# A change to a kernel

A Trainium2 kernel in raw Bass. Each change is traced through the code before it is run; then its result is given, and at the end why.

## The inputs

From the reference program:

~~~python
kernel_name = 'mk_adaln_attn_ffn_d1_seqx_r8_ce6c6a'
~~~

The reference program's inputs, by name, type and shape:

~~~text
x: float32 [32, 32, 512]
itok_B_0_15: int32 [32]
itok_B_78_3631: int32 [32]
L0_cond_weights: float32 [16, 32, 32]
L0_attn_Wq: float32 [512, 4096]
L0_attn_bq: float32 [4096]
L0_attn_Wk: float32 [512, 4096]
L0_attn_bk: float32 [4096]
L0_attn_Wv: float32 [512, 4096]
L0_attn_bv: float32 [4096]
L0_attn_Wo: float32 [4096, 512]
L0_attn_bo: float32 [512]
L0_attn_gq: float32 [4096]
L0_attn_gk: float32 [4096]
L0_cond2_log_dt: float32 [32]
L0_cond2_C: float32 [32, 64, 2]
L0_cond2_log_A_real: float32 [32, 64]
L0_cond2_A_imag: float32 [32, 64]
L0_cond2_D: float32 [32]
L0_ffn_gate: float32 [8, 16]
L0_ffn_kernel: float32 [512, 512]
L0_ffn_bias: float32 [512]
L0_ffn_lora_A: float32 [16, 32, 512]
L0_ffn_lora_B: float32 [16, 512, 32]
L0_ffn_lora_A_shared: float32 [32, 512]
L0_ffn_lora_B_shared: float32 [512, 32]
~~~

## The kernel

This version passes the check below. Parts that the changes do not touch are left out, as marked.

~~~python
import itertools
from contextlib import ExitStack
import concourse.bass as bass
from concourse import mybir
F32 = mybir.dt.float32
F32R = mybir.dt.float32r
I32 = mybir.dt.int32
ALU = mybir.AluOpType
ACT = mybir.ActivationFunctionType
AX_X = mybir.AxisListType.X
P = 128
BATCH, SEQ, FEAT = 32, 32, 512
TOK = BATCH * SEQ
HEADS, HD = 32, 128
INNER = HEADS * HD
KC = FEAT // P
G = TOK // P
MIX_ORDER = (0, 4, 1, 5, 2, 3, 6, 7)
BPG = P // SEQ
MIXF_ACT = (1, 3, 5, 7)
HALF = TOK // 2
QUAD = 4
NQ = HEADS // QUAD
OCT = 8
PAIR_BANK = (2, 4, 0, 6)
PV_BANK = (2, 3, 4, 5)
# ... lines 27 to 32 stand in the diff
NSTATE = 64
CL, CA = 32, FEAT // 32
PADL = P + FEAT
RMS_EPS = 1e-6
PI = 3.141592653589793
C1 = 6.28125
C2 = 0.0019350051879882812
# ... lines 40 to 48 left out
def build_program(nc, x, cond_idx, lengths, cond_w, wq, bq, wk, bk, wv, bv, wo, bo, gq, gk,
# ... lines 50 to 52 left out
    with ctx:
        def sb(name, shape, dt=F32, scope=ctx):
            return scope.enter_context(nc.sbuf_tensor(name, shape, dt))
        def sem(name):
            return ctx.enter_context(nc.semaphore(name))
        def overlay(*lots):
            made = []
            for n, lot in enumerate(lots):
                scope = ctx if n == len(lots) - 1 else ExitStack()
                made.append([sb(name, shape, dt, scope) for name, shape, dt in lot])
                if scope is not ctx:
                    scope.close()
            return made
        psum = ctx.enter_context(nc.psum_tensor("psum", [P, 8 * 512], F32))
        def bank(n, width=512):
            return psum[:, n * 512:n * 512 + width]
        ident = sb("ident", [P, P])
# ... lines 70 to 90 left out
        (toep1,), (at_hi0, at_lo0), (mix_hi, mix_lo) = overlay(
            [("toep1", [P, 16, 512], F32)],
            [("at_hi0", [P, OCT, HALF], F32R), ("at_lo0", [P, OCT, HALF], F32R)],
            [("mix_hi", [P, KC, TOK], F32R), ("mix_lo", [P, KC, TOK], F32R)])
        ((mix_w, cond_nat, cond_i, cond_f, cond_no, onehot, prm_nat), (b_sum, _, a_sum, gated),
         (toep0,), (ax_hi, ax_lo), (scores,)) = overlay(
            [("mix_w", [P, G, P], F32), ("cond_nat", [P, 32 * 32], F32),
             ("cond_i", [NCOND, BATCH], I32), ("cond_f", [P, BPG, BATCH], F32), ("cond_no", [P, 1], F32),
             ("onehot", [P, BPG, BATCH], F32),
             ("prm_nat", [32, 10, P], F32),
             ],
            [("b_sum", [P, G, KC, RANK], F32), gap(20), ("a_sum", [P, G, P], F32), ("gated", [P, KC * G * RANK], F32)],
            [("toep0", [P, 16, 512], F32)],
            [("ax_hi", [P, G, P], F32R), ("ax_lo", [P, G, P], F32R)],
            [("scores", [P, HEADS, G, 32], F32)])
        (mix_f,), (wv_raw,), (p_blocks,), (x2p,) = overlay(
# ... lines 107 to 117 stand in the diff
        bo_rows = turns[:].rearrange("p a b -> p (a b)")
        ((_, x_nat),
         (_, wo_raw_a, _, wo_raw_b),
         (_, rr0, _, rr1, _, rr2, _, rr3),
         (_, ang, expo, mult, quarter, quarter_pi),
         (_, la_nat, lb_nat),
# ... lines 124 to 129 left out
         (acc, at_lo1, wo_lo_a, wo_hi_a, wo_lo_b, wo_hi_b, _, at_hi1, _)) = overlay(
            [gap(76), ("x_nat", [P, G, FEAT], F32)],
            [gap(32), ("wo_raw_a", [P, QUAD, FEAT], F32), gap(8), ("wo_raw_b", [P, QUAD, FEAT], F32)],
# ... lines 133 to 135 left out
            [gap(96), ("la_nat", [P, NLORA, P], F32), ("lb_nat", [P, KC, NLORA, RANK], F32)],
            [gap(96), ("a_turn", [P, G, KC, RANK], F32), ("b_turn", [P, G, KC, 32], F32)],
            [gap(64), ("ffn_raw", [P, KC, FEAT], F32)],
            [("t_hi", [P, KC, TOK], F32R), ("t_lo", [P, KC, TOK], F32R)] +
# ... lines 140 to 143 left out
            [("v_sb", [P, 4, HG, 512], F32)],
            [gap(104), ("b_lo", [P, G // 2, FEAT], F32R)],
            [gap(16), ("y_lo", [P, KC, BATCH, SEQ], F32R), gap(4), ("fb_rows", [P, FEAT], F32), ("mask", [P, FEAT], F32),
             ("b_hi", [P, G // 2, FEAT], F32R), ("y_t", [P, KC, BATCH, SEQ], F32), ("ffn_lo", [P, KC, FEAT], F32R),
             ("ffn_hi", [P, KC, FEAT], F32R), ("y_hi", [P, KC, BATCH, SEQ], F32R), ("a_all", [P, KC, G, 2 * RANK], F32),
             ("b_all", [P, G // 2, FEAT], F32)],
            [("acc", [P, G, FEAT], F32), ("at_lo1", [P, OCT, HALF], F32R),
             ("wo_lo_a", [P, QUAD, FEAT], F32R), ("wo_hi_a", [P, QUAD, FEAT], F32R),
             ("wo_lo_b", [P, QUAD, FEAT], F32R), ("wo_hi_b", [P, QUAD, FEAT], F32R), gap(16),
# ... lines 153 to 174 left out
        x_in = [sem(f"x_in{n}") for n in range(4)]
# ... lines 176 to 198 left out
        bo_in, acc_in, acc_set = sem("bo_in"), [sem("acc_in0"), sem("acc_in1")], sem("acc_set")
# ... lines 200 to 206 left out
        wohi_ok, wolo_ok, wo_half = sem("wohi_ok"), sem("wolo_ok"), sem("wo_half")
        pv_mm, ahi_ok, alo_ok = sem("pv_mm"), sem("ahi_ok"), sem("alo_ok")
        wo_mm, acc_ok = sem("wo_mm"), sem("acc_ok")
        blocks_zero, soft, e_ok, p_ok = sem("blocks_zero"), sem("soft"), sem("e_ok"), sem("p_ok")
        toep_in0, toep_in1, ffn_in, bias_in = (sem(n) for n in ("toep_in0", "toep_in1", "ffn_in", "bias_in"))
        la_in, lb_in, gate_in, las_in, lbs_in = (sem(n) for n in ("la_in", "lb_in", "gate_in", "las_in", "lbs_in"))
# ... lines 213 to 218 stand in the diff
        turn_mm, yt_ok = sem("turn_mm"), sem("yt_ok")
        out_mm, out_ok = sem("out_mm"), sem("out_ok")
        out_dma = [sem("out_dma0"), sem("out_dma1")]
        x_rows = x.rearrange("(g p) f -> p g f", p=P)
        out_rows = out.rearrange("(g p) f -> g p f", p=P)
        wqk_cols = [w.rearrange("(c p) n -> p c n", p=P) for w in (wq, wk)]
# ... lines 225 to 234 left out
            n = dims[-1][1]
            dims[-1] = [-1, n]
            return bass.AP(ap.tensor, ap.offset + n - 1, dims)
        def quadrant(b):
            return slice(32 * b, 32 * b + 32)
        block = ctx.enter_context(nc.Block())
# ... lines 241 to 247 stand in the diff
            load_x(2)
            def load_qk(h, slot):
                for m in range(2):
                    sp.dma_start(w_raw[slot][:, 2 - 2 * m:4 - 2 * m, :].rearrange("p b (c n) -> p (b c) n", n=HD),
                                 wqk_cols[m][:, :, bass.ds(h * HD, HD)]).then_inc(w_in[slot], 16)
            load_qk(0, 0)
# ... lines 254 to 257 left out
            sp.dma_start(len_row_i[:], bass.AP(lengths.tensor, 0, [[0, BPG], [1, BATCH], [1, 1]])).then_inc(misc_in, 16)
# ... lines 259 to 263 left out
            sp.dma_start(lbs_nat[:], lora_bs.rearrange("(c p) r -> p c r", p=P)).then_inc(lbs_in, 16)
            for q in range(4):
                sp.dma_start(las_nat[quadrant(q)], lora_as.rearrange("r (c q f) -> q r c f", q=4, f=32)[q]).then_inc(las_in, 16)
# ... lines 267 to 270 left out
            for c in range(KC):
                sp.dma_start(a_scr[:, c, :, 0:RANK], repeat(las_t[:, c, :], 1, G)).then_inc(shared_out, 16)
            for q in range(4):
                sp.dma_start(bs_scr.rearrange("r (c q o) -> q r c o", q=4, o=32)[q], lbs_t[quadrant(q)]).then_inc(shared_out, 16)
            sp.wait_ge(kzero_ok, 1)
            sp.dma_start(kpad[:, FEAT:], kzero[:, :]).then_inc(kpad_out, 16)
# ... lines 277 to 280 left out
            def load_v(t, block):
                cols = (2 * t + block // 2) * 512
                k = slice(2 * (block % 2), 2 * (block % 2) + 2)
                sp.dma_start(wv_raw[:, block], wv_cols[:, k, cols:cols + 512]).then_inc(wv_in[block], 16)
            def spill(t, part, done, groups=slice(0, HG)):
                sp.dma_start(v_scr[t, :, part, 512 * groups.start:512 * groups.stop],
                             v_sb[:, part, groups, :].rearrange("p g n -> p (g n)")).then_inc(done, 16)
            def load_o(m, part):
                quad = 2 * GROUP_ORDER[m] + part
                tile = (wo_raw_a, wo_raw_b)[part]
                sp.dma_start(tile[:], wo_rows[:, quad * QUAD:quad * QUAD + QUAD, :]).then_inc(wo_in[part], 16)
            def load_unit(n):
                group, half = UNITS[n]
                sp.wait_ge(pv_mm, OCT * n)
                sp.dma_start(v_sb[:, 0:2].rearrange("p b g n -> p b (g n)"),
                             v_scr[group, :, 2 * half:2 * half + 2]).then_inc(vu_in, 16)
# ... lines 297 to 299 left out
            for t in range(3):
# ... lines 301 to 318 left out
                for pair in range(2):
                    sp.wait_ge(vc21_ok, 2 * t + pair + 1)
                    spill(t, V_K1, vk1_out[pair], slice(2 * pair, 2 * pair + 2))
            sp.wait_ge(vp_mm, 2 * 25)
            load_o(0, 0)
            sp.wait_ge(vp_mm, 2 * 27)
            load_o(0, 1)
            sp.wait_ge(ang_ok, 1)
# ... lines 327 to 333 stand in the diff
                sp.wait_ge(done, 16 * 3)
            def next_weights(n):
                sp.wait_ge(wo_half, n + 1)
                load_o(n // 2 + 1, 0)
                sp.wait_ge(wo_mm, HG * n + HG)
                load_o(n // 2 + 1, 1)
            sp.wait_ge(kern_mm, 1)
            for c in range(KC):
                sp.dma_start(la_nat[quadrant(c)], lora_a[:, :, P * c:P * c + P].rearrange("n r f -> r n f")).then_inc(la_in, 16)
            for c in range(KC):
                sp.dma_start(lb_nat[:, c], lora_b.rearrange("n (c p) r -> c p n r", p=P)[c]).then_inc(lb_in, 16)
            sp.wait_ge(kern_d, 4)
            for q in range(4):
                sp.dma_start(kpad[8 * q:8 * q + 8, 0:FEAT].rearrange("h (a c) -> a h c", a=CA),
# ... lines 348 to 364 left out
            for c in range(KC):
                for q in range(4):
                    sp.dma_start(a_scr[quadrant(q), c, :, RANK:], a_turn[quadrant(c), :, q, :]).then_inc(lora_out, 16)
            for q in range(4):
                sp.dma_start(b_scr.rearrange("r g (c q o) -> q r (g c) o", q=4, o=32)[q],
                             b_turn[quadrant(q)].rearrange("r g c o -> r (g c) o")).then_inc(lora_out, 16)
# ... lines 371 to 373 left out
            for k in range(2):
                lo = 2 * RANK * k
                sp.dma_start(b_all[lo:lo + RANK], bass.AP(bs_scr.tensor, 0, [[FEAT, RANK], [0, G // 2], [1, FEAT]])).then_inc(b_in, 16)
                sp.dma_start(b_all[lo + RANK:lo + 2 * RANK], b_scr.rearrange("r (j k) o -> k r j o", k=2)[k]).then_inc(b_in, 16)
            sp.wait_ge(wo_mm, HG * 8)
            sp.dma_start(fb_rows[:], every_partition(ffn_b, FEAT)).then_inc(bias_in, 16)
            for g in range(G):
                sp.wait_ge(out_ok, g + 1)
                sp.dma_start(out_rows[g], o_stage[:, g % 2, :]).then_inc(out_dma[g % 2], 16)
# ... lines 383 to 385 left out
        def _(pool):
# ... lines 387 to 393 left out
            gp.memset(ident[:], 0.0).then_inc(const_ok, 1)
            pool.wait_ge(const_ok, 2)
            gp.affine_select(out=ident[:], in_=ident[:], compare_op=ALU.not_equal, fill=1.0, base=0,
                             pattern=[[-1, P]], channel_multiplier=1).then_inc(const_ok, 1)
            gp.memset(mix_w[:], 0.0).then_inc(blank_ok, 1)
            def combine(h, slot, count, early=False):
                def part(name):
# ... lines 401 to 407 left out
                gp.tensor_tensor(part("s1"), part("k1"), part("k2"), ALU.add).then_inc(done, 1)
                gp.tensor_tensor(part("s3"), part("q1"), part("k1"), ALU.subtract).then_inc(done, 1)
                pool.wait_ge(done, base + 2)
                gp.tensor_tensor(part("s2"), part("s1"), part("q1"), ALU.subtract).then_inc(done, 1)
                pool.wait_ge(done, base + 3)
                gp.tensor_tensor(part("s4"), part("q2"), part("s2"), ALU.subtract).then_inc(done, 1)
            def token_sums(n):
                b11, b12, b21, b22 = (mix_f[:, chunks, HALF * i + P * n:HALF * i + P * n + P]
                                      for chunks in (slice(0, 2), slice(2, 4)) for i in range(2))
# ... lines 417 to 426 left out
            for part in range(2):
                src = prm_nat[:, 9, :].rearrange("h (n two) -> h n two", two=2)[:, :, part]
                gp.tensor_copy(prm_nat[:, 7 + part, :].rearrange("h (d n) -> h d n", d=2),
# ... lines 430 to 445 left out
            gp.memset(kzero[:], 0.0).then_inc(kzero_ok, 1)
            def exp_reduce(x, k, poly):
# ... lines 448 to 451 left out
                for part in (LN2_HI, LN2_LO):
                    step(gp.tensor_scalar(poly, k, -part, None, ALU.mult))
# ... lines 454 to 535 left out
            gp.iota(mult[:, 32:64], [[0, 2], [-32, 16]], base=FEAT - 32, channel_multiplier=0, allow_small_or_imprecise_dtypes=True)
# ... lines 537 to 547 left out
            def reduce_angles(a, b):
                k, an = turns[:, 0:b - a, :], ang[:, a:b, :]
                qt = repeat(quarter[:, a:b], 2, 32)
                pr = prod[:, 0:b - a, :]
# ... lines 552 to 556 left out
                for part in (C1, C2, C3):
                    step(gp.tensor_scalar(pr, k, -part, None, ALU.mult))
# ... lines 559 to 603 left out
            for cols, coeff in ((slice(32, 48), "ei"), (slice(48, 64), "er")):
                step(gp.tensor_tensor(ang[:, cols, :], ang[:, cols, :], expo[:, 32:48, :], ALU.mult))
                step(gp.tensor_tensor(ang[:, cols, :], ang[:, cols, :], repeat(sm(coeff), 1, 16), ALU.mult))
            gp.tensor_tensor(u_tab[:], ang[:, 32:48, :], ang[:, 48:64, :], ALU.add).then_inc(tab_ok, 1)
            pool.wait_ge(bo_in, 16)
            for half in (1, 0):
                pool.wait_ge(acc_in[half], 16)
                for g in range(HG * half, HG * half + HG):
                    gp.tensor_tensor(acc[:, g, :], acc[:, g, :], bo_rows, ALU.add).then_inc(acc_set, 1)
            def mix_lora(which):
                terms = [0]
                for n in range(NLORA):
# ... lines 616 to 620 left out
                    else:
                        weights = repeat(lb_nat[:, :, n:n + 1, :].rearrange("p c n r -> p c (n r)"), 1, G)
                        gates = repeat(repeat(gates, 2, RANK), 2, KC)
# ... lines 624 to 628 left out
                    else:
                        term = gated[:].rearrange("p (g c r) -> p g c r", g=G, c=KC)
# ... lines 631 to 637 left out
            for q in range(4):
                rows = slice(32 * q, 32 * q + CA)
# ... lines 640 to 643 left out
            pool.wait_ge(la_in, 16 * KC)
# ... lines 645 to 647 left out
            pool.wait_ge(lb_in, 16 * KC)
            mix_lora(1)
            pool.wait_ge(wo_mm, HG * 8)
            gp.iota(mask[:], [[1, FEAT]], base=0, channel_multiplier=0,
                    allow_small_or_imprecise_dtypes=True).then_inc(mask_ok, 1)
            pool.wait_ge(mask_ok, 1)
# ... lines 654 to 660 stand in the diff
            mm = nc.tensor.matmul
            def product3(out, terms, close=True, fresh=True):
                last = None
                for n, (lh, ll, rh, rl) in enumerate(terms):
                    mm(out, lh, rh, start=(fresh and n == 0), stop=False)
                    mm(out, lh, rl, start=False, stop=False)
                    last = mm(out, ll, rh, start=False, stop=(close and n == len(terms) - 1))
                return last
            def spin(n, tile, to):
                for _ in range(n):
                    mm(bank(to, P), tile, tile, start=True, stop=True)
# ... lines 672 to 676 left out
            for n in range(2):
                mm(bank(n), onehot[:].rearrange("n q b -> n (q b)"),
# ... lines 679 to 681 left out
            pe.wait_ge(mixw_ok, 2)
            for n, g in enumerate(MIX_ORDER):
                pe.wait_ge(x_in[g // 2], 16)
                if n >= 6:
                    pe.wait_ge(mixlo_ok, n - 5)
                    if n == 6:
# ... lines 688 to 694 stand in the diff
            pe.wait_ge(c_dup, 2)
            for n in range(9):
                last = nc.tensor.transpose(bank(1)[:, 32 * n:32 * n + 32], prm_nat[:, n, :], ident[0:32, 0:32])
            last.then_inc(prm_mm, 1)
            TOK1, TOK2 = slice(0, HALF), slice(HALF, TOK)
            K1, K2 = (0, 1), (2, 3)
            def product(n, block, slot, hi, lo, chunks, tok):
                last = None
                for i, c in enumerate(chunks):
                    wh = w_hi[slot][:, W[block], HD * i:HD * i + HD]
                    wl = w_lo[slot][:, W[block], HD * i:HD * i + HD]
                    mm(bank(n), wh, hi[:, c, tok], start=(i == 0), stop=False)
                    mm(bank(n), wh, lo[:, c, tok], start=False, stop=False)
                    last = mm(bank(n), wl, hi[:, c, tok], start=False, stop=(i == 1))
# ... lines 709 to 723 left out
            def head_scores(h, slot):
# ... lines 725 to 732 left out
                for g in range(G):
                    for b in range(BPG):
                        tok = slice(P * g + SEQ * b, P * g + SEQ * b + SEQ)
                        last = mm(bank(6)[quadrant(b), SEQ * g:SEQ * g + SEQ], qk_sb[:, slot, 0, tok],
# ... lines 737 to 770 left out
            def first_head(n, which, tok):
                last = None
                for c in range(KC):
# ... lines 774 to 776 left out
                    mm(bank(n), wh, mix_hi[:, c, tok], start=(c == 0), stop=False)
                    mm(bank(n), wh, mix_lo[:, c, tok], start=False, stop=False)
                    last = mm(bank(n), wl, mix_hi[:, c, tok], start=False, stop=(c == KC - 1))
# ... lines 780 to 792 left out
            VALUE = ((mix_hi, mix_lo, K1, 0), (mix_hi, mix_lo, K2, 0), (t_hi, t_lo, K2, 1), (t_hi, t_lo, K1, 0),
                     (mix_hi, mix_lo, K2, 1), (t_hi, t_lo, K1, 1), (t_hi, t_lo, K2, 0))
            def value_pair(t, j, pair):
                hi, lo, chunks, half = VALUE[j]
                slot = (7 * t + j) % 4
                b = PAIR_BANK[(14 * t + 2 * j + pair) % 4]
                for n in range(2):
                    g = HG * half + 2 * pair + n
# ... lines 801 to 841 left out
            def norm_sums():
                pe.wait_ge(k_sum, HEADS - 1)
                for b in range(BPG):
                    last = mm(bank(7, G * SEQ)[quadrant(b), :], ones[:, quadrant(b)],
                              sumsq[:, 1, :].rearrange("p (g b k) -> p b g k", g=G, b=BPG)[:, b], start=True, stop=True,
# ... lines 847 to 849 left out
                for g in range(G):
                    for b in range(BPG):
                        last = mm(bank(7)[quadrant(b), G * SEQ + g:G * SEQ + g + 1],
                                  sumsq[:, 0, P * g + SEQ * b:P * g + SEQ * b + SEQ],
# ... lines 854 to 857 left out
            def attend(n):
# ... lines 859 to 868 left out
                for u in range(OCT):
                    part = (1 if u < QUAD else 0) + (2 if n == 0 else 0)
                    cols = slice(HD * (u % QUAD), HD * (u % QUAD) + HD)
# ... lines 872 to 875 left out
                    for g in range(HG):
                        last = mm(bank(PV_BANK[u % 4])[:, P * g:P * g + P], v_sb[:, part, g, cols], p_blocks[:, u, g, :],
                                  start=True, stop=True)
                    last.then_inc(pv_mm, 1)
            def project_first(n):
# ... lines 881 to 883 left out
                for g in range(HG):
                    if n == 0:
                        pe.wait_ge(vc21_ok, 8)
                    else:
                        pe.wait_ge(acc_ok, HG * (n - 1) + g + 1)
                    tok = slice(P * g, P * g + P)
                    for h in range(QUAD):
                        mm(bank(O_BANK[g]), at_hi[:, h, tok], wo_hi_a[:, h, :], start=(h == 0), stop=False)
                        mm(bank(O_BANK[g]), at_hi[:, h, tok], wo_lo_a[:, h, :], start=False, stop=False)
                        last = mm(bank(O_BANK[g]), at_lo[:, h, tok], wo_hi_a[:, h, :], start=False, stop=False)
                last.then_inc(wo_half, 1)
            def project_second(n, g):
# ... lines 896 to 898 left out
                tok = slice(P * g, P * g + P)
                for h in range(QUAD):
                    mm(bank(O_BANK[g]), at_hi[:, QUAD + h, tok], wo_hi_b[:, h, :], start=False, stop=False)
                    mm(bank(O_BANK[g]), at_hi[:, QUAD + h, tok], wo_lo_b[:, h, :], start=False, stop=False)
                    last = mm(bank(O_BANK[g]), at_lo[:, QUAD + h, tok], wo_hi_b[:, h, :], start=False, stop=(h == QUAD - 1))
                last.then_inc(wo_mm, 1)
            def kern():
                pe.wait_ge(tab_ok, 1)
                pe.wait_ge(alo_ok, OCT)
                for h in range(SEQ):
                    i, q = h // 4, h % 4
                    last = mm(bank(4)[32 * q:32 * q + CA, CL * i:CL * i + CL], u_tab[:, :, 8 * q + i],
                              expo[:, 0:CL, 8 * q + i], start=True, stop=True, tile_position=(0, 32 * q))
                last.then_inc(kern_mm, 1)
            for n in range(7):
                attend(n)
                project_first(n)
                for g in range(HG):
# ... lines 917 to 942 stand in the diff
                if u == 4:
                    pe.wait_ge(toep_in1, 16)
                if u >= 2:
                    pe.wait_ge(y_ok, u - 1)
                toep = toep0 if u < 4 else toep1
# ... lines 948 to 954 stand in the diff
            def turn(u):
                pe.wait_ge(y_ok, u + 1)
                if u >= 2:
                    pe.wait_ge(ylo_ok, u - 1)
                    pe.wait_ge(yt_ok, u - 1)
                for c in range(KC):
                    last = nc.tensor.transpose(bank(4 + u % 2)[:, P * c:P * c + P], y_tok[:, u % 2, P * c:P * c + P],
# ... lines 962 to 968 stand in the diff
                turn(u - 1)
            turn(7)
            pe.wait_ge(yt_ok, 8)
            pe.wait_ge(a_in, 16)
            for j in range(G // 2):
                for c in range(KC):
                    for k in range(2):
                        g = 2 * j + k
                        last = mm(bank(0)[2 * RANK * k:2 * RANK * k + 2 * RANK, P * j:P * j + P], a_all[:, c, g, :],
                                  y_t[:, c, BPG * g:BPG * g + BPG, :], start=(c == 0), stop=(c == KC - 1),
# ... lines 979 to 984 left out
            def feed_forward(g, first):
                batches = slice(BPG * g, BPG * g + BPG)
                return product3(bank(OUT_BANK[g % 4]), [(y_hi[:, c, batches, :], y_lo[:, c, batches, :], ffn_hi[:, c, :], ffn_lo[:, c, :])
                                                        for c in range(KC)], close=not first, fresh=first)
            def low_rank_up(j, first):
                for n, (left, right) in enumerate(((ax_hi, b_hi), (ax_hi, b_lo), (ax_lo, b_hi))):
                    for k in range(2):
                        rows = slice(2 * RANK * k, 2 * RANK * k + 2 * RANK)
                        last = mm(bank(OUT_BANK[(2 * j + k) % 4]), left[rows, 2 * j + k, :], right[rows, j, :],
# ... lines 994 to 1001 left out
            for j in range(1, G // 2):
                if j >= 2:
                    pe.wait_ge(out_ok, 2 * j - 2)
# ... lines 1005 to 1008 left out
        def _(act):
            sc = nc.scalar
            spacer = act.alloc_register("spacer")
            def here(index):
                if isinstance(index, int):
                    return index
                act.reg_mov(spacer, index)
                return act.snap(spacer, min_val=0, max_val=HEADS - 1)
            act.dma_start(cond_i[:], every_partition(cond_idx, BATCH, NCOND)).then_inc(cond_in, 16)
            act.wait_ge(probe_ok, 1)
            sc.activation(probe[:], probe[:], ACT.Copy).then_inc(probe_done, 1)
# ... lines 1020 to 1025 left out
            def split_hi(slot, lo, hi):
                return sc.activation(w_hi[slot][:, lo:hi, :].rearrange("p b n -> p (b n)"),
                                     w_raw[slot][:, lo + 1:hi + 1, :].rearrange("p b n -> p (b n)"), ACT.Copy)
            def mix_out(n):
                tok = slice(P * MIX_ORDER[n], P * MIX_ORDER[n] + P)
                act.wait_ge(mix_mm, n + 1)
                src = bank(2 + n % 6).rearrange("p (c t) -> p c t", c=KC)
                if n in MIXF_ACT:
                    sc.activation(mix_f[:, :, tok], src, ACT.Copy)
                sc.activation(mix_hi[:, :, tok], src, ACT.Copy).then_inc(mixhi_ok, 1)
            act.wait_ge(w_in[0], 32)
            sc.activation(w_hi[0][:, 0:4, :].rearrange("p b n -> p (b n)"),
                          w_raw[0][:, 0:4, :].rearrange("p b n -> p (b n)"), ACT.Copy).then_inc(whi0_ok, 1)
# ... lines 1039 to 1041 left out
            sc.activation(params[:].rearrange("p n h -> p (n h)"), bank(1, 288), ACT.Copy).then_inc(prm_ok, 1)
# ... lines 1043 to 1047 left out
            def halves(n):
                return slice(HALF * n, HALF * n + HALF)
            def t_hi_out(n):
                chunks, tok = ((slice(0, 2), 0), (slice(0, 2), 1), (slice(2, 4), 1), (slice(2, 4), 0))[n]
                act.wait_ge(t_ok, 9 + n)
                act.wait_ge(t3_ok, n + 1)
                sc.activation(t_hi[:, chunks, halves(tok)], mix_f[:, chunks, halves(tok)], ACT.Copy).then_inc(thi_ok, 1)
            def extract(h):
                act.wait_ge(s_mm, h + 1)
                dst = scores[:].rearrange("p h g k -> p (h g k)")[:, bass.ds(here(h) * (G * 32), G * 32)]
                sc.activation(dst, bank(6, G * 32), ACT.Copy).then_inc(s_ok, 1)
            def first_out(which, tok, n, product_done, vector, done):
                act.wait_ge(product_done, 1)
                sc.activation(qk_sb[:, 0, which, halves(tok)], bank(n), ACT.Identity, bias=bias(vector, 0)).then_inc(done, 1)
            def square_k(h, slot):
# ... lines 1063 to 1071 left out
                sc.activation(out, qk_sb[:, slot, 1, :], ACT.Square).then_inc(k_sq, 1)
# ... lines 1073 to 1083 left out
            def split_value(jj):
# ... lines 1085 to 1098 left out
                sc.activation(flat2(ring_hi[jj % 4][:]), value_raw(j, t), ACT.Copy).then_inc(wvhi_ok, 1)
            def head(h, slot, last_head=False):
# ... lines 1101 to 1104 left out
                sc.activation(qk_sb[:, slot, 1, halves(0)], bank(0), ACT.Identity, bias=bias("bk", h)).then_inc(p1_ok, 1)
# ... lines 1106 to 1123 left out
                if first:
                    sc.activation(sumsq[:, 0, :], qk_sb[:, slot, 0, :], ACT.Square).then_inc(q_sq, 1)
                else:
                    if not (isinstance(h, int) and h < 2):
                        act.wait_ge(q_sum, h - 1)
                    sc.activation(sq[:, 0, :], qk_sb[:, slot, 0, :], ACT.Square).then_inc(q_sq, 1)
# ... lines 1130 to 1132 left out
                at = here(h)
                sc.activation(qk_sb[:, slot, 0, :], qk_sb[:, slot, 0, :], ACT.Copy,
                              scale=gqk[:, bass.ds(at, 1)]).then_inc(q_ok, 1)
# ... lines 1136 to 1144 left out
            def value_first(t, pair):
# ... lines 1146 to 1149 left out
                sc.activation(v_sb[:, V_K1, 2 * pair:2 * pair + 2, :].rearrange("p g n -> p (g n)"), bank(b, 1024),
                              ACT.Copy).then_inc(v1_ok, 1)
            def exp_scores(n):
                act.wait_ge(soft, n * 6 + 3)
                sc.activation(sm_s[:], sm_s[:], ACT.Exp).then_inc(e_ok, 1)
            def attn_out(n):
                at_hi = attn(n)[0]
                for u in range(OCT):
                    act.wait_ge(pv_mm, OCT * n + u + 1)
                    h = OCT * UNITS[n][0] + u
                    sc.activation(at_hi[:, u, :], bank(PV_BANK[u % 4]), ACT.Identity,
                                  bias=params[:, PARAM["bv"], h:h + 1]).then_inc(ahi_ok, 1)
            def split_o(m, part):
                hi, raw = ((wo_hi_a, wo_raw_a), (wo_hi_b, wo_raw_b))[part]
                act.wait_ge(wo_in[part], m * 16 + 16)
                if m == 0:
                    act.wait_ge(vp_mm, 2 * (26 + 2 * part))
                sc.activation(hi[:].rearrange("p h n -> p (h n)"), raw[:].rearrange("p h n -> p (h n)"),
                              ACT.Copy).then_inc(wohi_ok, 1)
            def tables():
                act.wait_ge(ang_ok, 1)
                sc.activation(sm("thx"), sm("xr"), ACT.Tanh, scale=0.5).then_inc(fn_ok, 1)
                sc.activation(ang[:], ang[:], ACT.Sin).then_inc(fn_ok, 1)
                sc.activation(expo[:], expo[:], ACT.Exp).then_inc(fn_ok, 1)
# ... lines 1174 to 1179 left out
            sc.activation(probe[:], probe[:], ACT.Sqrt).then_inc(probe_done, 1)
            act.wait_ge(norm, 1)
            sc.activation(var_k[:], inv_norm[:], ACT.Sqrt).then_inc(std_ok, 1)
            act.wait_ge(probe_done, 2)
            sc.activation(probe[:], probe[:], ACT.Exp).then_inc(probe_done, 1)
            for i in range(1, 28):
# ... lines 1186 to 1195 left out
                if i == 24:
                    act.wait_ge(const_ok, 3)
                    act.wait_ge(wvlo_ok, 28)
                    sc.activation(p_blocks[:].rearrange("p h g q -> p (h g) q"), repeat(ident[:], 1, OCT * HG), ACT.Copy,
# ... lines 1200 to 1202 left out
            def kern_out():
                act.wait_ge(kern_mm, 1)
                act.wait_ge(acc_set, G)
                for q in range(4):
                    rows = slice(32 * q, 32 * q + CA)
                    last = sc.activation(k_sb[rows].rearrange("a h c -> a (h c)"), bank(4, 8 * CL)[rows, :], ACT.Copy)
                last.then_inc(kern_ok, 1)
            for n in range(8):
                attn_out(n)
                if n % 2 == 0:
                    split_o(n // 2, 1)
                if n < 4:
                    exp_scores(n + 1)
                if n == 0:
                    kern_out()
                if n % 2 == 1 and n < 7:
# ... lines 1219 to 1230 stand in the diff
            for u in range(8):
                act.wait_ge(turn_mm, u + 1)
                part = slice(4 * u, 4 * u + 4)
                turned = bank(4 + u % 2).rearrange("p (c s b) -> p c b s", c=KC, s=4)
                if u < 7:
                    sc.activation(y_hi[:, :, :, part], turned, ACT.Copy).then_inc(yhi_ok, 1)
                    sc.activation(y_t[:, :, :, part], turned, ACT.Copy).then_inc(yt_ok, 1)
                else:
                    sc.activation(y_t[:, :, :, part], turned, ACT.Copy).then_inc(yt_ok, 1)
                    sc.activation(y_hi[:, :, :, part], turned, ACT.Copy).then_inc(yhi_ok, 1)
                if u == 3:
                    act.wait_ge(b_in, 64)
                    sc.activation(b_hi[:].rearrange("p j n -> p (j n)"), b_all[:].rearrange("p j n -> p (j n)"),
                                  ACT.Copy).then_inc(bhi_ok, 1)
# ... lines 1245 to 1249 left out
            for k in range(2):
                sc.activation(half_groups(ax_hi, k), low_rank(k), ACT.Copy).then_inc(axhi_ok, 1)
        @block.vector
        def _(dve):
# ... lines 1254 to 1260 left out
            own = bass.AP(own.tensor, own.offset, [list(own.ap[0]), [BATCH + 1, BPG], [BPG, G]])
            v.tensor_copy(own, cond_i[:].rearrange("n (g q) -> n q g", q=BPG)).then_inc(condf_ok, 1)
# ... lines 1263 to 1271 left out
            for n in range(2):
                dve.wait_ge(mixw_mm, n + 1)
                v.transpose(mix_w[:].rearrange("p g (b d) -> p d (g b)", d=32)[:, 16 * n:16 * n + 16, :],
# ... lines 1275 to 1279 left out
            def mix_out(n):
                tok = slice(P * MIX_ORDER[n], P * MIX_ORDER[n] + P)
                src = bank(2 + n % 6).rearrange("p (c t) -> p c t", c=KC)
# ... lines 1283 to 1292 left out
            b11, b12, b21, b22 = (mix_f[:, chunks, HALF * i + P * 3:HALF * i + P * 4]
                                  for chunks in (slice(0, 2), slice(2, 4)) for i in range(2))
# ... lines 1295 to 1302 left out
            def halves(n):
                return slice(HALF * n, HALF * n + HALF)
            CH1, CH2 = slice(0, 2), slice(2, 4)
# ... lines 1306 to 1383 left out
            v.transpose(las_t[:], las_nat[:]).then_inc(lora_tr, 1)
            dve.wait_ge(lbs_in, 16)
            v.transpose(lbs_t[:], lbs_nat[:]).then_inc(lora_tr, 1)
# ... lines 1387 to 1394 left out
            def value_post(t, j, pair):
                def part(n):
                    return v_sb[:, n, 2 * pair:2 * pair + 2, :].rearrange("p g n -> p (g n)")
                q1, q2, k1, k2 = part(V_Q1), part(V_Q2), part(V_K1), part(V_K2)
# ... lines 1399 to 1426 left out
            def norms():
                dve.wait_ge(vk_mm, 1)
                dve.wait_ge(vq_mm, 1)
                v.tensor_scalar(var_k[:].rearrange("p g k -> p (g k)"), bank(7, G * SEQ), 1.0 / INNER, RMS_EPS,
                                ALU.mult, ALU.add).then_inc(var_ok, 1)
                v.tensor_scalar(var_q[:], bank(7)[:, G * SEQ:G * SEQ + G], 1.0 / INNER, RMS_EPS, ALU.mult, ALU.add).then_inc(var_ok, 1)
# ... lines 1433 to 1435 left out
            def inverse_norms():
                dve.wait_ge(std_ok, 1)
                tmp = sm_s[:, 0:2].rearrange("p h g k -> p (h g) k")
# ... lines 1439 to 1450 left out
            def soft_max(n):
                if n > 0:
                    dve.wait_ge(p_ok, n)
                group, half = UNITS[n]
                heads = scores[:, OCT * group:OCT * group + OCT, HG * half:HG * half + HG, :]
                v.tensor_tensor(sm_s[:].rearrange("p h g k -> p h (g k)"), heads.rearrange("p h g k -> p h (g k)"),
                                repeat(inv_norm[:, HG * half:HG * half + HG, :].rearrange("p g k -> p (g k)"), 1, OCT),
                                ALU.mult).then_inc(soft, 1)
                dve.wait_ge(soft, n * 6 + 1)
                v.tensor_reduce(row_max[:], flat(sm_s), AX_X, ALU.max).then_inc(soft, 1)
                dve.wait_ge(soft, n * 6 + 2)
                v.tensor_tensor(flat(sm_s), flat(sm_s), repeat(row_max[:], 2, 32), ALU.subtract).then_inc(soft, 1)
            def soft_norm(n):
                dve.wait_ge(e_ok, n + 1)
                v.tensor_reduce(row_sum[:], flat(sm_s), AX_X, ALU.add).then_inc(soft, 1)
# ... lines 1466 to 1468 left out
                v.tensor_tensor(flat(sm_s), flat(sm_s), repeat(row_inv[:], 2, 32), ALU.mult).then_inc(soft, 1)
            def spread(n):
# ... lines 1471 to 1475 left out
                for b in range(BPG):
                    last = v.transpose(p_blocks[quadrant(b), :, :, quadrant(b)].rearrange("p h g q -> p (h g) q"),
                                       sm_s[quadrant(b)].rearrange("p h g k -> p (h g) k"))
                last.then_inc(p_ok, 1)
            def split_o(m, part):
                hi, lo, raw = ((wo_hi_a, wo_lo_a, wo_raw_a), (wo_hi_b, wo_lo_b, wo_raw_b))[part]
                dve.wait_ge(wohi_ok, 2 * m + part + 1)
# ... lines 1483 to 1504 left out
            def attn_out(n, heads=range(OCT)):
                at_hi, at_lo = attn(n)
                for u in heads:
                    h = OCT * UNITS[n][0] + u
                    dve.wait_ge(ahi_ok, OCT * n + u + 1)
                    v.scalar_tensor_tensor(at_lo[:, u, :], bank(PV_BANK[u % 4]), params[:, PARAM["bv"], h:h + 1],
                                           at_hi[:, u, :].bitcast(F32), ALU.add, ALU.subtract).then_inc(alo_ok, 1)
            def accumulate(n, groups):
                group, half = UNITS[n]
                for g in groups:
                    dve.wait_ge(wo_mm, HG * n + g + 1)
                    if n < 2:
                        dve.wait_ge(acc_set, HG * n + HG)
                    else:
                        before = (0, 0, 1, 0, 2, 3, 4, 5)[n]
                        dve.wait_ge(acc_ok, HG * before + g + 1)
                    at = HG * half + g
                    v.tensor_tensor(acc[:, at, :], bank(O_BANK[g]), acc[:, at, :], ALU.add).then_inc(acc_ok, 1)
# ... lines 1523 to 1529 left out
            accumulate(0, range(HG))
# ... lines 1531 to 1534 left out
            accumulate(1, (0, 1))
            split_o(1, 0)
            accumulate(1, (2, 3))
# ... lines 1538 to 1543 left out
            for n in range(3, 8):
                attn_out(n, range(QUAD))
                if n == 3:
                    accumulate(2, range(HG))
                attn_out(n, range(QUAD, OCT))
                if n % 2 == 0:
                    split_o(n // 2, 1)
                if n < 7:
                    soft_norm(n + 1)
                    spread(n + 1)
                if n + 2 < 8:
                    soft_max(n + 2)
                if n == 7:
# ... lines 1557 to 1566 stand in the diff
            dve.wait_ge(mask_ok, 2)
            def y_low(u):
                dve.wait_ge(yhi_ok, u + 1)
                dve.wait_ge(yt_ok, u + 1)
                part = slice(4 * u, 4 * u + 4)
                v.tensor_tensor(y_lo[:, :, :, part], bank(4 + u % 2).rearrange("p (c s b) -> p c b s", c=KC, s=4),
                                y_hi[:, :, :, part].bitcast(F32), ALU.subtract).then_inc(ylo_ok, 1)
            for u in range(8):
# ... lines 1575 to 1577 left out
                v.tensor_tensor(y_tok[:, u % 2, :], bank(2 + u % 2), mask[:], ALU.mult).then_inc(y_ok, 1)
# ... lines 1579 to 1585 left out
            for k in range(2):
                rows = slice(2 * RANK * k, 2 * RANK * k + 2 * RANK)
                dve.wait_ge(axhi_ok, k + 1)
                v.tensor_tensor(ax_lo[rows].rearrange("p (j k) t -> p k j t", k=2)[:, k],
                                bank(0)[rows, :].rearrange("p (j t) -> p j t", j=G // 2),
                                ax_hi[rows].rearrange("p (j k) t -> p k j t", k=2)[:, k].bitcast(F32),
                                ALU.subtract).then_inc(axlo_ok, 1)
            dve.wait_ge(bias_ok, G)
            for g in range(G):
# ... lines 1595 to 1601 stand in the diff
        ("wk", "L0_attn_Wk", (FEAT, INNER), F32), ("bk", "L0_attn_bk", (INNER,), F32),
        ("wv", "L0_attn_Wv", (FEAT, INNER), F32), ("bv", "L0_attn_bv", (INNER,), F32),
        ("wo", "L0_attn_Wo", (INNER, FEAT), F32), ("bo", "L0_attn_bo", (FEAT,), F32),
        ("gq", "L0_attn_gq", (INNER,), F32), ("gk", "L0_attn_gk", (INNER,), F32),
        ("log_dt", "L0_cond2_log_dt", (SEQ,), F32), ("ssm_c", "L0_cond2_C", (SEQ, NSTATE, 2), F32),
        ("log_a", "L0_cond2_log_A_real", (SEQ, NSTATE), F32), ("a_im", "L0_cond2_A_imag", (SEQ, NSTATE), F32),
        ("ssm_d", "L0_cond2_D", (SEQ,), F32), ("gate", "L0_ffn_gate", (G, NLORA), F32),
        ("ffn_w", "L0_ffn_kernel", (FEAT, FEAT), F32), ("ffn_b", "L0_ffn_bias", (FEAT,), F32),
        ("lora_a", "L0_ffn_lora_A", (NLORA, RANK, FEAT), F32), ("lora_b", "L0_ffn_lora_B", (NLORA, FEAT, RANK), F32),
        ("lora_as", "L0_ffn_lora_A_shared", (RANK, FEAT), F32), ("lora_bs", "L0_ffn_lora_B_shared", (FEAT, RANK), F32)]
def kernel(**inputs):
# ... lines 1613 to 1620 left out
    for name, shape in (("a_scr", (P, KC, G, 2 * RANK)), ("b_scr", (RANK, G, FEAT)), ("bs_scr", (RANK, FEAT))):
        args[name] = nc.dram_tensor(f"{name}_dram", shape, F32, kind="Internal").ap()
    args["v_scr"] = nc.dram_tensor("v_scr_dram", (3, P, 4, HG * 512), F32, kind="Internal").ap()
    args["kpad"] = nc.dram_tensor("kpad_dram", (SEQ, PADL), F32, kind="Internal").ap()
    args["out"] = nc.dram_tensor("out_dram", (TOK, FEAT), F32, kind="ExternalOutput").ap()
    build_program(nc, **args)
    result = run_bass_kernel_spmd(nc, [arrays], core_ids=[0])
    return result.results[0]["out_dram"].reshape(BATCH, SEQ, FEAT)
~~~

## The check

Each version is built for the chip and then run in the instruction-level simulator with its race detector on. The run must end, and the outputs must be finite and agree with the reference within bounds. A version can fail by a data race, a semaphore race, a deadlock, NaN or inf, wrong values, a read of memory that it has not written, or a refusal by the build. The simulator fills memory that was never written with NaN and refuses most reads of bytes that still belong to an earlier tile.

## Change 1, to the kernel above

~~~diff
--- before.py
+++ after.py
@@ -27,6 +27,7 @@
 O_BANK = (0, 1, 6, 7)
 OUT_BANK = (6, 7, 4, 5)
 GROUP_ORDER = (3, 0, 1, 2)
+GROUP_AT = (0, 2, 4, 6, 1, 3, 5, 7)
 UNITS = ((3, 1), (3, 0), (0, 0), (0, 1), (1, 0), (1, 1), (2, 0), (2, 1))
 HG = G // 2
 NCOND, NLORA, RANK = 16, 16, 32
@@ -107,11 +108,12 @@
             [("mix_f", [P, KC, TOK], F32)],
             [("wv_raw", [P, 4, 2, 512], F32)],
             [("p_blocks", [P, OCT, HG, P], F32)],
-            [("x2p", [P, SEQ, KC, BATCH], F32)])
-        (las_nat, las_t, lbs_nat, lbs_t, kzero), (sm_s, turns, prod), (y_tok, o_stage) = overlay(
+            [("x2p", [P, KC, G, BPG, SEQ], F32)])
+        (las_nat, las_t, lbs_nat, lbs_t, kzero), (sm_s, turns, prod), (x2_turn,), (y_tok, o_stage) = overlay(
             [("las_nat", [P, KC, 32], F32), ("las_t", [P, KC, RANK], F32),
              ("lbs_nat", [P, KC, RANK], F32), ("lbs_t", [P, KC, 32], F32), ("kzero", [32, P], F32)],
             [("sm_s", [P, OCT, HG, 32], F32), ("turns", [P, 16, 32], F32), ("prod", [P, 16, 32], F32)],
+            [("x2_turn", [P, KC, KC, HG, SEQ], F32)],
             [("y_tok", [P, 2, FEAT], F32), ("o_stage", [P, 2, FEAT], F32)])
         u_tab = prod
         k_sb = turns[:, 0:8, :]
@@ -213,6 +215,7 @@
         lora_tr, lora, turned, shared_out, lora_out = (sem(n) for n in ("lora_tr", "lora", "turned", "shared_out", "lora_out"))
         a_in, b_in, fhi_ok, flo_ok, yhi_ok, ylo_ok = (sem(n) for n in ("a_in", "b_in", "fhi_ok", "flo_ok", "yhi_ok", "ylo_ok"))
         mask_ok, x2p_ok, xt_mm = sem("mask_ok"), sem("x2p_ok"), sem("xt_mm")
+        x2_turned, x2_moved = sem("x2_turned"), sem("x2_moved")
         conv_mm, y_ok, ax_mm, axhi_ok, axlo_ok, bhi_ok, blo_ok = (
             sem(n) for n in ("conv_mm", "y_ok", "ax_mm", "axhi_ok", "axlo_ok", "bhi_ok", "blo_ok"))
         bias_ok = sem("bias_ok")
@@ -241,7 +244,7 @@
         @block.sync
         def _(sp):
             def load_x(n):
-                sp.dma_start(x_nat[:, 2 * n:2 * n + 2, :], x_rows[:, 2 * n:2 * n + 2, :]).then_inc(x_in[n], 16)
+                sp.dma_start(x_nat[:, 2 * n:2 * n + 2, :], x_rows[:, GROUP_AT[2 * n]:GROUP_AT[2 * n] + 3:2, :]).then_inc(x_in[n], 16)
             for n in range(2):
                 sp.dma_start(cond_nat[NCOND * n:NCOND * n + NCOND], cond_w.rearrange("n c d -> n (c d)")).then_inc(cond_in, 16)
             load_x(0)
@@ -327,7 +330,7 @@
             sp.dma_start(bo_rows, every_partition(bo, FEAT)).then_inc(bo_in, 16)
             sp.wait_ge(vp_mm, 2 * 28)
             for half in (1, 0):
-                sp.dma_start(acc[:, HG * half:HG * half + HG, :], x_rows[:, HG * half:HG * half + HG, :]).then_inc(acc_in[half], 16)
+                sp.dma_start(acc[:, HG * half:HG * half + HG, :], x_rows[:, half:G:2, :]).then_inc(acc_in[half], 16)
             for done in (vq1_out, vq2_out, vk2_out):
                 sp.wait_ge(done, 16 * 3)
             for done in vk1_out:
@@ -654,7 +657,10 @@
             gp.tensor_scalar(mask[:], mask[:], len_col[:, 0:1], None, ALU.is_lt).then_inc(mask_ok, 1)
             pool.wait_ge(bias_in, 16)
             for g in range(G):
-                pool.wait_ge(xt_mm, g + 1)
+                if g < HG:
+                    pool.wait_ge(x2_turned, g + 1)
+                else:
+                    pool.wait_ge(xt_mm, g - 3 if g < 7 else 5)
                 gp.tensor_tensor(acc[:, g, :], acc[:, g, :], fb_rows[:], ALU.add).then_inc(bias_ok, 1)
         @block.tensor
         def _(pe):
@@ -688,7 +694,7 @@
                         pe.wait_ge(mixf_ok, 1)
                 for c in range(KC):
                     last = mm(bank(2 + n % 6)[:, P * c:P * c + P], x_nat[:, g, P * c:P * c + P],
-                              mix_w[:, g, :], start=True, stop=True)
+                              mix_w[:, GROUP_AT[g], :], start=True, stop=True)
                 last.then_inc(mix_mm, 1)
             pe.wait_ge(const_ok, 3)
             pe.wait_ge(prm_in, 16 * 9)
@@ -917,26 +923,28 @@
                     project_second(n, g)
                     if n == 0 and g == 1:
                         kern()
-            def transpose_x2(g):
-                pe.wait_ge(acc_ok, HG * 6 + g + 1)
-                if g >= 4:
-                    pe.wait_ge(x2p_ok, g - 3)
-                for c in range(KC):
-                    last = nc.tensor.transpose(bank(PV_BANK[g % 4])[:, P * c:P * c + P], acc[:, g, P * c:P * c + P], ident[:, :])
+            def transpose_x2(g, part=range(KC), to=None):
+                for c in part:
+                    last = nc.tensor.transpose(bank(PV_BANK[g % 4] if to is None else to)[:, P * c:P * c + P], acc[:, g, P * c:P * c + P], ident[:, :])
                 last.then_inc(xt_mm, 1)
             attend(7)
             project_first(7)
             pe.wait_ge(alo_ok, OCT * 8)
-            for g in range(4):
-                transpose_x2(g)
             project_second(7, 0)
             project_second(7, 1)
+            pe.wait_ge(acc_ok, HG * 7 + 1)
             transpose_x2(4)
             project_second(7, 2)
+            pe.wait_ge(acc_ok, HG * 7 + 2)
             transpose_x2(5)
             project_second(7, 3)
+            pe.wait_ge(acc_ok, HG * 7 + 3)
             transpose_x2(6)
-            transpose_x2(7)
+            pe.wait_ge(acc_ok, HG * 7 + 4)
+            transpose_x2(7, range(0, 2))
+            pe.wait_ge(acc_ok, HG * 7 + 5)
+            pe.wait_ge(x2p_ok, 1)
+            transpose_x2(7, range(2, 4), PV_BANK[0])
             def convolve(u):
                 if u == 0:
                     pe.wait_ge(toep_in0, 16)
@@ -948,7 +956,7 @@
                 for c in range(KC):
                     for q in range(BPG):
                         ch = 4 * u + q
-                        last = mm(bank(2 + u % 2)[quadrant(q), P * c:FEAT], x2p[:, ch, c, :],
+                        last = mm(bank(2 + u % 2)[quadrant(q), P * c:FEAT], x2p[:, c, :, :, ch].rearrange("p g b -> p (g b)"),
                                   backwards(toep[:, ch % 16, P * c:FEAT]), start=(c == 0), stop=(c == KC - 1),
                                   tile_position=(0, 32 * q))
                 last.then_inc(conv_mm, 1)
@@ -962,7 +970,8 @@
                                                ident[:, :])
                 last.then_inc(turn_mm, 1)
             spin(5, ident[:, :], 7)
-            pe.wait_ge(x2p_ok, G)
+            pe.wait_ge(x2_moved, 16 * BPG * KC)
+            pe.wait_ge(x2p_ok, HG + 1)
             convolve(0)
             for u in range(1, 8):
                 convolve(u)
@@ -1219,12 +1228,19 @@
                     split_o(n // 2 + 1, 0)
                 if 3 <= n < 6:
                     exp_scores(n + 2)
-            def x2_out(g):
-                act.wait_ge(xt_mm, g + 1)
-                sc.activation(x2p[:, :, :, BPG * g:BPG * g + BPG].rearrange("p s c b -> p c b s"),
-                              bank(PV_BANK[g % 4]).rearrange("p (c b s) -> p c b s", c=KC, b=BPG), ACT.Copy).then_inc(x2p_ok, 1)
-            for g in range(G):
-                x2_out(g)
+            act.wait_ge(x2_turned, HG)
+            for b in range(BPG):
+                for k in range(KC):
+                    act.dma_start(x2p[quadrant(k)].rearrange("p c (g e) b s -> p e b (c g) s", e=2)[:, 0, b],
+                                  x2_turn[quadrant(b), k].rearrange("p c g s -> p (c g) s")).then_inc(x2_moved, 16)
+            def x2_out(n, g, part=slice(0, KC), at=None):
+                act.wait_ge(xt_mm, n)
+                sc.activation(x2p[:, part, GROUP_AT[g], :, :],
+                              bank(PV_BANK[g % 4] if at is None else at).rearrange("p (c b s) -> p c b s", c=KC, b=BPG)[:, part], ACT.Copy).then_inc(x2p_ok, 1)
+            for n in range(1, 4):
+                x2_out(n, n + 3)
+            x2_out(4, 7, slice(0, 2))
+            x2_out(5, 7, slice(2, 4), PV_BANK[0])
             act.wait_ge(ffn_in, 16)
             sc.activation(ffn_hi[:].rearrange("p c n -> p (c n)"), ffn_raw[:].rearrange("p c n -> p (c n)"),
                           ACT.Copy).then_inc(fhi_ok, 1)
@@ -1557,10 +1573,20 @@
                     dve.wait_ge(lora, 2 * (2 * NLORA - 1))
                     v.transpose(a_turn[:].rearrange("p g c r -> p (g c) r"), a_sum[:].rearrange("p g (c f) -> p (g c) f", f=32)).then_inc(turned, 1)
                     v.transpose(b_turn[:].rearrange("p g c o -> p (g c) o"), b_sum[:].rearrange("p g c r -> p (g c) r")).then_inc(turned, 1)
+                    dve.wait_ge(acc_ok, HG * 7)
+                    for g in range(HG):
+                        v.transpose(x2_turn[:, :, :, g, :].rearrange("p k c s -> p c k s"),
+                                    acc[:, g, :].rearrange("p (c k f) -> p c k f", c=KC, k=KC)).then_inc(x2_turned, 1)
                 accumulate(n, (0, 1))
                 if n % 2 == 1 and n < 7:
                     split_o(n // 2 + 1, 0)
-                accumulate(n, (2, 3))
+                accumulate(n, (2, 3) if n < 7 else (2,))
+            for half in range(2):
+                cols = slice(256 * half, 256 * half + 256)
+                if half == 0:
+                    dve.wait_ge(wo_mm, HG * 8)
+                    dve.wait_ge(acc_ok, HG * 6)
+                v.tensor_tensor(acc[:, 7, cols], bank(O_BANK[3])[:, cols], acc[:, 7, cols], ALU.add).then_inc(acc_ok, 1)
             dve.wait_ge(fhi_ok, 1)
             v.tensor_tensor(ffn_lo[:].rearrange("p c n -> p (c n)"), ffn_raw[:].rearrange("p c n -> p (c n)"),
                             ffn_hi[:].rearrange("p c n -> p (c n)").bitcast(F32), ALU.subtract).then_inc(flo_ok, 1)
@@ -1595,7 +1621,7 @@
                 dve.wait_ge(out_mm, g + 1)
                 if g >= 2:
                     dve.wait_ge(out_dma[g % 2], 16 * (g // 2))
-                v.tensor_tensor(o_stage[:, g % 2, :], bank(OUT_BANK[g % 4]), acc[:, g, :], ALU.add).then_inc(out_ok, 1)
+                v.tensor_tensor(o_stage[:, g % 2, :], bank(OUT_BANK[g % 4]), acc[:, GROUP_AT.index(g), :], ALU.add).then_inc(out_ok, 1)
 _INS = [("x", "x", (TOK, FEAT), F32), ("cond_idx", "itok_B_0_15", (BATCH,), I32),
         ("lengths", "itok_B_78_3631", (BATCH,), I32), ("cond_w", "L0_cond_weights", (NCOND, 32, 32), F32),
         ("wq", "L0_attn_Wq", (FEAT, INNER), F32), ("bq", "L0_attn_bq", (INNER,), F32),
~~~

### Trace

1. Hunks in order.
- `GROUP_AT = (0, 2, 4, 6, 1, 3, 5, 7)`: slot to group.
- `x2p` becomes `[P, KC, G, BPG, SEQ]`; `x2_turn` joins the overlay of `sm_s, turns, prod` and `y_tok, o_stage`.
- New semaphores `x2_turned`, `x2_moved`.
- Sync `load_x` and the `acc` load: strided group slices.
- Pool: the bias loop's waits.
- TensorE: `mix_w[:, GROUP_AT[g], :]`; only slots 4 to 7 are transposed, slot 7 in two parts; the `convolve` operand and its waits.
- ScalarE: 16 DMAs `x2_turn` to `x2p`; `x2_out` for five pieces.
- VectorE: four transposes of `acc[:, 0..3]`; unit 7's last accumulation in halves.
- VectorE output: `acc[:, GROUP_AT.index(g), :]`.

2. Slots and groups. `load_x(0)` takes `0:3:2`, groups 0, 2; n=1 takes `4:7:2`, 4, 6; n=2 takes `1:4:2`, 1, 3; n=3 takes `5:8:2`, 5, 7, inside 8. Slot g thus holds `GROUP_AT[g]`, and the mix uses `mix_w[:, GROUP_AT[g], :]`. `acc` half 0 takes `0:8:2`, half 1 `1:8:2`: the same map. Attention is per batch and never mixes groups. `soft_max` as printed uses no lengths. The output reads slot `GROUP_AT.index(g)` for group g. The permutation is consistent.

3. Sizes. `x2_turn` is 4·4·4·32·4 = 8192 bytes. `sm_s` 4096 + `turns` 2048 + `prod` 2048 = 8192; `y_tok` and `o_stage` are 4096 each. `x2p` stays 16384 bytes. No growth.

4. The VectorE transpose. Input `acc[:, g]` viewed as p, c, k, f has strides 128, 32, 1; the output viewed as p, c, k, s has strides 128, 512, 1. Both have three free dims, as other VectorE operands here do. With 32×32 blocks, `x2_turn[32b+f, k, c, g, s] = acc[32b+s, g, 128c+32k+f]`. Both operands are SBUF F32. Nothing printed limits a transpose to two free dims, though the Trainium skill does not give its pattern rule.

5. The DMA. Destination `x2p[quadrant(k)]` as `p e b (c g) s`, e=0: c stride 1024, g stride 256 with count 4, so (c g) merges. Shape [32, 16, 32]. Source `x2_turn[quadrant(b), k]`: c stride 128, g stride 32, also [32, 16, 32]. The value lands at `x2p[32k+f, c, 2g, b, s]`, the right feature, group and batch. Partition steps stay in dim 0. First trip b=0,k=0 and last b=3,k=3 fill all 16 quadrant pairs. Count: 16 DMAs × 16 = 256 = `16 * BPG * KC`. The wait is for the total, so partial completions cannot satisfy it.

6. Is `acc[:, 0..3]` final when turned? Half-0 units are n = 1, 2, 4, 6. `dve.wait_ge(acc_ok, HG * 7)` is 28, the increments of units 0 to 6, all issued earlier on VectorE in program order. No self-deadlock, and the read-after-write is covered by a semaphore.

7. Does x2p overwrite live `p_blocks`? The DMA follows `act.wait_ge(x2_turned, HG)`, and ScalarE's own `attn_out(7)` has already waited `pv_mm` to 64, the last `attend(7)` matmul. Closed by that wait.

8. Does `x2_turn` overwrite live `sm_s`, `turns` or `prod`?
- `sm_s`: its last reader, `spread(7)`, runs on VectorE in iteration 6 before `accumulate(6, ...)`, whose increment reaches 28. ScalarE's last exponential comes before it through `e_ok`. Closed.
- `u_tab` in `prod`: read by `kern()` on TensorE, complete at `kern_mm`, long before `pv_mm` 64. Closed.
- `k_sb` in `turns`: ScalarE writes it, Pool adds to it up to `kern_d`, then Sync sends it to `kpad`. That DMA must finish before `x2_turn[:, 2]`, which covers bytes 4096 on. VectorE prints no wait on `kpad_out` here. The overlay's former next user, `y_tok`/`o_stage`, sat behind `toep_in0`. An order could come through Sync: if it waits `kpad_out` before a `load_unit` or `load_o` that unit 7 uses, VectorE has it through `vu_in`, `pv_mm`, `ahi_ok`. Lines 348 to 364, where that wait and those loads stand, are left out. This stays an open risk, not a shown fault. By time the DMA belongs to about unit 0, far earlier.

9. `y_tok` over `x2_turn`: VectorE writes `y_tok` after `conv_mm`, and `convolve(0)` follows `pe.wait_ge(x2_moved, ...)`. The 16 DMA reads are complete. Closed.

10. TensorE chain and counts. `project_second(7,0)` and `(7,1)` raise `wo_mm` to 29, 30. VectorE accumulates g=0, 1: `acc_ok` 29, 30. TensorE waits 29, transposes slot 4 into bank 2; `project_second(7,2)`, wait 30, slot 5 into bank 3; `project_second(7,3)` gives `wo_mm` 32, wait 31, slot 6 into bank 4. VectorE's `(2,)` gives 31; the halves wait `wo_mm` 32 and `acc_ok` 24 (unit 5's last, as `before` gives) and raise 32, 33. TensorE waits 32 and transposes chunks 0, 1 (columns 0 to 255) into bank 5, then waits 33 and `x2p_ok` 1 for chunks 2, 3 into bank 2. The needed `wo_mm` is always issued before TensorE waits, so no cycle appears.

11. PSUM. Banks 2 to 5 were last read by `attn_out(7)`; `pe.wait_ge(alo_ok, OCT * 8)` covers VectorE and, through `ahi_ok`, ScalarE. Bank 2's reuse follows `x2p_ok` 1, ScalarE's copy of slot 4. Bank 7 is read in halves by VectorE and rewritten by `spin(5, ..., 7)` only after `acc_ok` 33. `convolve` writes banks 2 and 3 after `x2p_ok` 5. No bank × quadrant meeting, the skill's PSUM collision rule, is left.

12. ScalarE. `x2_out(1,4)`, `(2,5)`, `(3,6)` read banks 2, 3, 4; `x2_out(4,7)` reads bank 5 chunks 0 and 1; `x2_out(5,7)` reads bank 2 chunks 2 and 3. Five increments match `HG + 1`. Destinations are groups 1, 3, 5, 7, disjoint from the DMAs' even groups, so every byte of `x2p` is written.

13. `convolve`: `x2p[:, c, :, :, ch]` has g stride 128 and b stride 32 with count 4, so it merges into 32 columns in true batch order. The output and mask order is unchanged.

14. Pool. g=0..3 wait `x2_turned` 1..4, after the sole remaining reader. g=4, 5, 6 wait `xt_mm` 1, 2, 3; g=7 waits 5. `xt_mm` rises 1 to 5. No wait for 8 remains in the printed lines.

15. Weighing. Addressing, counts and banks close. The riskiest new access is the VectorE write of `x2_turn` over `turns`: its `sm_s` part is closed by `acc_ok` 28, but its order after the `kpad` DMA rests on left-out Sync lines. A data race there is the only candidate failure. The printed lines show no certain fault, so a pass is the forecast.

Verdict before the run: it passes the check (chance of passing: 71 in 100).

### Result

The version passed the check.

## Why change 1 passed

A near version failed with a data race:

~~~text
PsumBankConflict: PSUM bank conflict (core 0): Activation READ(psum) and the earlier PE WRITE(psum) both use PSUM bank 5, partitions 0-31, and nothing orders them: the earlier instruction is PE instruction #4205 and engine Activation is only synchronized with PE instructions through #4203.
Prior Instruction I-3607 :  PE Matmult out=[dt.float32@psum_set+2944:[[4096, 128], [1, 128]]] in=[dt.float32@ident_set:[[128, 128], [1, 128]], dt.float32@acc_set+3968:[[4096, 128], [1, 128]]] start_tensor_calc=True stop_tensor_calc=True is_transpose=True tile_size=(128, 128) tile_position=(0, 0)  update:S[xt_mm]++1
[cut]
~~~

From that version to this one:

~~~diff
--- before.py
+++ after.py
@@ -924,7 +924,7 @@
                     if n == 0 and g == 1:
                         kern()
-            def transpose_x2(g, part=range(KC)):
+            def transpose_x2(g, part=range(KC), to=None):
                 for c in part:
-                    last = nc.tensor.transpose(bank(PV_BANK[g % 4])[:, P * c:P * c + P], acc[:, g, P * c:P * c + P], ident[:, :])
+                    last = nc.tensor.transpose(bank(PV_BANK[g % 4] if to is None else to)[:, P * c:P * c + P], acc[:, g, P * c:P * c + P], ident[:, :])
                 last.then_inc(xt_mm, 1)
             attend(7)
@@ -941,7 +941,9 @@
             pe.wait_ge(acc_ok, HG * 7 + 3)
             transpose_x2(6)
-            for half in range(2):
-                pe.wait_ge(acc_ok, HG * 7 + 4 + half)
-                transpose_x2(7, range(2 * half, 2 * half + 2))
+            pe.wait_ge(acc_ok, HG * 7 + 4)
+            transpose_x2(7, range(0, 2))
+            pe.wait_ge(acc_ok, HG * 7 + 5)
+            pe.wait_ge(x2p_ok, 1)
+            transpose_x2(7, range(2, 4), PV_BANK[0])
             def convolve(u):
                 if u == 0:
@@ -1232,12 +1234,12 @@
                     act.dma_start(x2p[quadrant(k)].rearrange("p c (g e) b s -> p e b (c g) s", e=2)[:, 0, b],
                                   x2_turn[quadrant(b), k].rearrange("p c g s -> p (c g) s")).then_inc(x2_moved, 16)
-            def x2_out(n, g, part=slice(0, KC)):
+            def x2_out(n, g, part=slice(0, KC), at=None):
                 act.wait_ge(xt_mm, n)
                 sc.activation(x2p[:, part, GROUP_AT[g], :, :],
-                              bank(PV_BANK[g % 4]).rearrange("p (c b s) -> p c b s", c=KC, b=BPG)[:, part], ACT.Copy).then_inc(x2p_ok, 1)
+                              bank(PV_BANK[g % 4] if at is None else at).rearrange("p (c b s) -> p c b s", c=KC, b=BPG)[:, part], ACT.Copy).then_inc(x2p_ok, 1)
             for n in range(1, 4):
                 x2_out(n, n + 3)
             x2_out(4, 7, slice(0, 2))
-            x2_out(5, 7, slice(2, 4))
+            x2_out(5, 7, slice(2, 4), PV_BANK[0])
             act.wait_ge(ffn_in, 16)
             sc.activation(ffn_hi[:].rearrange("p c n -> p (c n)"), ffn_raw[:].rearrange("p c n -> p (c n)"),
~~~

The easiest place to break is slot 7, whose transpose is split in two so that ScalarE can copy the first half early. `x2_out(4, 7, slice(0, 2))` waits only for `xt_mm` 4, so it may read while TensorE is still transposing chunks 2 and 3.

In the near version both halves went to `bank(PV_BANK[g % 4])`, which is bank 5 for g = 7. The message's write fits: output offset 2944 is 5·512 + 384 and input offset 3968 is 7·512 + 384, so it is chunk 3 of slot 7. Activation was synchronized only through PE instruction #4203 and the write is #4205. The message does not name the reading instruction; it is likely `x2_out(4, 7, slice(0, 2))`.

The columns are disjoint, but that does not help. The PSUM page says engines collide by bank and 32-partition quadrant, and the message agrees: bank 5, partitions 0-31.

Here `transpose_x2(7, range(2, 4), PV_BANK[0])` writes bank 2 instead, and `x2_out(5, 7, slice(2, 4), PV_BANK[0])` reads it there after `xt_mm` 5. Bank 2 still held slot 4, so `pe.wait_ge(x2p_ok, 1)` keeps TensorE off it until ScalarE's copy has finished.

On a chip. No chip run of this version is shown, and a pass in the simulator leaves that open.

The trace in hindsight. Steps 10 to 12 decided it: slot 7's halves use banks 5 and 2, ScalarE reads each from its own bank, and bank 2's reuse follows `x2p_ok` 1. The recount agrees: `acc_ok` reaches 33, `xt_mm` 5, `x2p_ok` 5 and `x2_moved` 256. The trace did not spell out that two halves in one bank would collide, and it ranked another access as riskiest.

Step 8 left open the order of the `x2_turn` write over `turns` after the `kpad` DMA, because the Sync lines are left out. The race detector reported nothing, so the simulator settles that doubt for this version.

To carry over. When a PSUM result is split so that another engine can read the first part while TensorE writes the next, check that the parts lie in different banks, or at least different quadrants, and that a wait covers the reused bank's last reader; disjoint columns are not enough.
